# A change to a kernel

A Trainium2 kernel in raw Bass. Each change is traced through the code before it is run; then its result is given, and at the end why.

## The inputs

From the reference program:

~~~python
kernel_name = 'mk_seq_postln_d2_jaxref_r8_0b02cb'
~~~

The reference program's inputs, by name, type and shape:

~~~text
L0_attn_x: float32 [32, 256, 128]
L0_attn_W_in: float32 [256, 128]
L0_attn_conv_w: float32 [128, 4]
L0_attn_conv_b: float32 [128]
L0_attn_W_dt: float32 [128, 128]
L0_attn_b_dt: float32 [128]
L0_attn_A_log: float32 [128, 16]
L0_attn_Bp: float32 [128, 16]
L0_attn_Cp: float32 [128, 16]
L0_attn_Dp: float32 [128]
L0_attn_W_out: float32 [128, 128]
L0_ffn_w1_w: float32 [512, 128]
L0_ffn_w1_s: float32 [512]
L0_ffn_w2_w: float32 [512, 128]
L0_ffn_w2_s: float32 [512]
L0_ffn_h1_w: float32 [512, 512]
L0_ffn_h1_s: float32 [512]
L0_ffn_h2_w: float32 [512, 512]
L0_ffn_h2_s: float32 [512]
L0_ffn_w3_w: float32 [128, 512]
L0_ffn_w3_s: float32 [128]
L1_attn_Wq: float32 [128, 1024]
L1_attn_Wk: float32 [128, 1024]
L1_attn_Wv: float32 [128, 1024]
L1_attn_W_pre_th: float32 [16, 16]
L1_attn_W_post_th: float32 [16, 16]
L1_attn_mem_k: float32 [16, 4, 64]
L1_attn_mem_v: float32 [16, 4, 64]
L1_attn_head_scale_params: float32 [1, 16, 1, 1]
L1_attn_Wg: float32 [128, 1024]
L1_attn_bg: float32 [1024]
L1_attn_Wo: float32 [1024, 128]
L1_ffn_w1_w: float32 [512, 128]
L1_ffn_w1_s: float32 [512]
L1_ffn_w2_w: float32 [512, 128]
L1_ffn_w2_s: float32 [512]
L1_ffn_h1_w: float32 [512, 512]
L1_ffn_h1_s: float32 [512]
L1_ffn_h2_w: float32 [512, 512]
L1_ffn_h2_s: float32 [512]
L1_ffn_w3_w: float32 [128, 512]
L1_ffn_w3_s: float32 [128]
~~~

## The kernel

This version passes the check below. Parts that the changes do not touch are left out, as marked.

~~~python
from contextlib import ExitStack
import numpy as np
import concourse.bass as bass
from concourse import mybir
F32 = mybir.dt.float32
ALU = mybir.AluOpType
ACT = mybir.ActivationFunctionType
AXIS = mybir.AxisListType
P = 128
SEQS, SEQ = 32, 256
STATES, TAPS = 16, 4
HID = 512
HC = HID // P
HEADS, DH, MEM, TOPK = 16, 64, 4, 64
INNER = HEADS * DH
IC = INNER // P
# ... lines 17 to 41 left out
    def sem(self, name):
        return self.ctx.enter_context(self.nc.semaphore(name))
# ... lines 44 to 68 left out
class Norm:
# ... lines 70 to 88 left out
    def act_root(self, act, k):
        k += self.base
        act.wait_ge(self.varied, k + 1)
        act.activation(self.var[:], self.right[:, 0:2], ACT.Identity, bias=self.eps[:]).then_inc(self.lifted, 1)
# ... lines 93 to 110 left out
def scale_hidden(dve, w, rows, scaled):
    for n, k in enumerate(("h1", "h2")):
        by_out = rows[:, 2 + n, :].unsqueeze(1).to_broadcast([P, HC, HID])
        dve.tensor_tensor(w[k][:], w[k][:], by_out, ALU.mult).then_inc(scaled, 1)
class Ffn:
    def __init__(self, room, banks):
        self.banks, self.base = banks, SEQS
        shapes = {"w1": [P, HID], "w2": [P, HID], "h1": [P, HC, HID], "h2": [P, HC, HID], "w3": [P, HID], "s3": [P, 1]}
        self.w = {k: room.sb("w_f1" + k, shape) for k, shape in shapes.items()}
        self.w3c, self.cen3 = room.sb("f1_w3c", [P, HC, P]), room.sb("f1_cen3", [P, P])
# ... lines 121 to 125 left out
    def hidden(self, room):
        self.a, self.b = room.sb("f1_a", [P, HC, SEQ]), room.sb("f1_b", [P, HC, SEQ])
# ... lines 128 to 130 left out
    def pe_fold(self, pe, bank):
        for c in range(HC):
# ... lines 133 to 156 left out
    def pe_hidden(self, pe, layer, m, src, made, ready=None):
        o = self.banks[m // 2]
        for c in range(HC):
            if ready and c % 2 == 0:
                pe.wait_ge(ready[0], ready[1] + c // 2 + 1)
            last = pe.matmul(o[:, (m % 2) * SEQ:(m % 2 + 1) * SEQ], self.w[layer][:, c, m * P:(m + 1) * P], src[:, c, :],
                             start=c == 0, stop=c == HC - 1)
# ... lines 164 to 179 left out
    def pe_w3(self, pe, k):
        k += self.base
        o = self.banks[0]
        for c in range(HC):
# ... lines 184 to 186 left out
class WideNorm:
    def __init__(self, room, sems, name, bank, meanmat, eps):
        self.bank, self.meanmat, self.eps = bank, meanmat, eps
# ... lines 190 to 214 left out
    def act_log(self, act, k):
# ... lines 216 to 218 left out
        act.activation(self.t[:], self.bank[:, SEQ:2 * SEQ], ACT.Ln, bias=self.eps[:]).then_inc(self.root.logged, 1)
# ... lines 220 to 237 left out
class Feed:
    def __init__(self, room, sems, banks):
        self.A, self.B, self.C, self.D, self.E = banks
        shapes = {"w1": [P, HID], "w2": [P, HID], "h1": [P, HC, HID], "h2": [P, HC, HID], "w3": [P, HID], "rows": [P, 4, HID],
                  "s3": [P, 1]}
        self.w = {k: room.sb("w_f0" + k, shape) for k, shape in shapes.items()}
        self.w3c, self.cen3 = room.sb("w3c", [P, HC, P]), room.sb("cen3", [P, P])
        self.a, self.b, self.c = (room.sb(f"f0_{n}", [P, HC, SEQ]) for n in ("a", "b", "c"))
# ... lines 246 to 282 left out
    def pe_hidden(self, pe, layer, m, o, src, made):
        for c in range(HC):
            last = pe.matmul(o[:, (m % 2) * SEQ:(m % 2 + 1) * SEQ], self.w[layer][:, c, m * P:(m + 1) * P], src[:, c, :],
                             start=c == 0, stop=c == HC - 1)
# ... lines 287 to 311 left out
    def pe_w3(self, pe, n, o):
        for c in range(HC):
            if c % 2 == 0:
                pe.wait_ge(self.h2_kept, 2 * n + c // 2 + 1)
            last = pe.matmul(o[:, 0:SEQ], self.w3c[:, c, :], self.c[:, c, :], start=c == 0, stop=c == HC - 1)
# ... lines 317 to 416 left out
        pool.wait_ge(self.k_squared, 4 * b + 2 * t + 2)
        pool.tensor_scalar(self.k_sq[t][:], self.k_sq[t][:], NORM_EPS ** 2, 1.0, ALU.max, ALU.mult).then_inc(self.k_clipped, 1)
    def k_step(self, pool, b, t):
        self.k_root.pool_step(pool, 2 * b + t, self.k_sq[t][:], self.rk[t][:], self.k_t[t][:])
    def first_square(self, act, t, f):
        act.wait_ge(self.k_made, 2 * t + f + 1)
        if t:
            act.wait_ge(self.k_squared, f + 1)
        act.activation(self.sq[:, f, :], self.FRONT[f][:], ACT.Square).then_inc(self.first_squared, 1)
    def first_sum(self, dve, t, f):
        dve.wait_ge(self.first_squared, 2 * t + f + 1)
        dve.tensor_reduce(self.k_sq[t][:, 8 * f:8 * f + 8], self.sq[:, f, :].rearrange("p (h d) -> p h d", d=DH), AXIS.X,
                          ALU.add).then_inc(self.k_squared, 1)
    def first_scale(self, dve, t):
        dve.wait_ge(self.k_root.stepped, Root.STEPS * (t + 1))
        for f in range(2):
            by_head = self.rk[t][:, 8 * f:8 * f + 8].unsqueeze(2).to_broadcast([P, 8, DH])
            dve.tensor_tensor(self.ktok[t][:, f * 512:(f + 1) * 512].rearrange("p (h d) -> p h d", d=DH),
                              self.FRONT[f][:].rearrange("p (h d) -> p h d", d=DH), by_head, ALU.mult).then_inc(self.k_scaled, 1)
    def q_step(self, pool, b):
        self.q_root.pool_step(pool, b, self.q_sq[:], self.rq[:], self.q_t[:])
    def q_clip(self, dve, b):
        dve.wait_ge(self.q_turned, b + 1)
        dve.tensor_scalar(self.q_sq[:], self.Q_TURN[:, 0:2 * HEADS], NORM_EPS ** 2, None, ALU.max).then_inc(self.q_clipped, 1)
class Shared:
    def __init__(self, nc, ctx, d):
        room = self.room = Room(nc, ctx)
        self.d = d
        self.bank = [ctx.enter_context(nc.psum_tensor(f"bank{i}", [P, 512], F32)) for i in range(8)]
        self.x_mid = nc.dram_tensor("x_mid", [P, SEQS * SEQ], F32).ap()
        self.scan_in, self.weights0_in, self.weights1_in = room.sem("scan_in"), room.sem("weights0_in"), room.sem("weights1_in")
        self.ident, self.meanmat = room.sb("w_ident", [P, P]), room.sb("w_meanmat", [P, P])
        self.wq, self.wk, self.wv, self.wg = (room.sb(n, [P, INNER]) for n in ("w_wq", "w_wk", "w_wv", "w_wg"))
        self.wo = room.sb("w_wo", [P, IC, P])
        self.esel, self.stack = room.sb("w_esel", [P, IC, 32]), room.sb("w_stack", [P, HEADS])
        self.cenmat, self.eps = room.sb("w_cenmat", [P, P]), room.sb("eps", [P, 1])
        self.mask = room.sb("w_mask", [P, 3, 2 * QG])
        self.hv = room.sb("w_hv", [P, 2 * IC])
        self.mk = room.sb("w_mk", [HEADS * MEM, 2 * DH])
        bank = self.bank
        self.f1 = Ffn(room, (bank[2], bank[7]))
        self.front = Front(self, room, room, (bank[0], bank[1], bank[5]))
        self.pre, self.post = room.sb("pre", [P, P]), room.sb("post", [P, P])
        self.hh, self.wo_mean, self.mkv = room.sb("hh", [P, 2 * IC]), room.sb("wo_mean", [P, IC]), room.sb("mkv", [KM, 4])
        self.mk_root = Root(room, "mk")
        self.mk_stage, self.memk_ready, self.wo_ready = room.sem("mk_stage"), room.sem("memk_ready"), room.sem("wo_ready")
        self.cleared, self.mixes_in, self.pre_ready = room.sem("cleared"), room.sem("mixes_in"), room.sem("pre_ready")
        self.mid_out = room.sems("mid_out", 2)
        self.mixed_end = [room.sem(f"mixer_{e}_end") for e in ("pe", "act", "dve", "pool")]
    def load_block1(self, queue):
        parts = {"wq": self.wq, "wk": self.wk, "wv": self.wv, "wg": self.wg, "wo": self.wo, "esel": self.esel,
                 "mask": self.mask, "hv": self.hv, "mk": self.mk, "stack": self.stack}
        for name, t in parts.items():
            queue.dma_start(t[:], self.d[name]).then_inc(self.weights1_in, 16)
        self.f1.load(queue, self.d, self.weights1_in)
    WEIGHTS1 = 16 * (10 + Ffn.LOADS + 1)
def mixer_phase(nc, sh, ctx):
    d, bank, ident = sh.d, sh.bank, sh.ident
    sems, room = sh.room, Room(nc, ctx)
    w_in, w_res, w_dt, w_out = (room.sb("w_" + n, [P, P]) for n in ("w_inT", "w_resT", "w_dtT", "w_out"))
    vec, ssm, cenmat, eps = room.sb("w_vec", [P, 7]), room.sb("w_ssm", [P, 3 * STATES]), sh.cenmat, sh.eps
    f1_rows = room.sb("w_f1rows", [P, 4, HID])
    FBANK = bank[0]
    f0 = sh.f0 = Feed(room, sems, bank[3:8])
    f1, front, mkv, mk_root = sh.f1, sh.front, sh.mkv, sh.mk_root
    SCAN0, WEIGHTS0 = 16 * 9, 16 * Feed.LOADS
    conv_b, b_dt, Dp = vec[:, 4:5], vec[:, 5:6], vec[:, 6:7]
    w_outc = room.sb("w_outc", [P, P])
    neg_a, bc = room.sb("neg_a", [P, STATES]), room.sb("bc", [P, STATES])
    NX, ND, NH = 4, 20, 4
    x_in = room.sbs("x_in", [P, SEQ], NX)
    xp, taps = room.sbs("xp", [P, 4 + SEQ], 2), room.sbs("taps", [P, SEQ], 2)
    xc, delta, dx, y = (room.sbs(n, [P, SEQ], 2) for n in ("xc", "delta", "dx", "y"))
    sres = room.sbs("sres", [P, SEQ], 3)
    va, e_, u, err, lu, rl = (room.sb("sp_" + n, [P, SEQ]) for n in ("va", "e", "u", "err", "lu", "rl"))
    dA, hs = room.sbs("dA", [P, SEQ], ND), room.sbs("hs", [P, SEQ], NH)
    z = room.sb("z", [P, SEQ])
    x_a, x_b = room.sbs("x_a", [P, SEQ], 3), room.sbs("x_b", [P, SEQ], 2)
    na = sh.na = WideNorm(room, sems, "na", bank[1], sh.meanmat, eps)
    nb = sh.nb = WideNorm(room, sems, "nb", bank[2], sh.meanmat, eps)
# ... lines 497 to 502 stand in the diff
    absed, rectified, exped, logged = (sems.sem(n) for n in ("absed", "rectified", "sp_exped", "sp_logged"))
    plus_made, erred, parted, dx_made = (sems.sem(n) for n in ("plus_made", "erred", "parted", "dx_made"))
    delta_made, y_begun = sems.sem("delta_made"), sems.sem("y_begun")
    decayed, scanned, summed, z_made = (sems.sem(n) for n in ("decayed", "scanned", "summed", "z_made"))
    PERIODS, FOLD, LATE = SEQS + 5, 4, 13
# ... lines 508 to 514 stand in the diff
    def seq(b):
        return 0 <= b < SEQS
    def sync(sp):
        for name, t in (("w_inT", w_in), ("ident", ident), ("vec", vec), ("ssm", ssm), ("w_resT", w_res), ("w_dtT", w_dt),
                        ("w_out", w_out), ("cenmat", cenmat), ("meanmat", sh.meanmat)):
            sp.dma_start(t[:], d[name]).then_inc(sh.scan_in, 16)
        for p in range(-1, PERIODS):
            for b in ([0, 1] if p == -1 else [p + 2]):
                if not seq(b):
                    continue
                if b >= NX:
                    sp.wait_ge(na.centred, b - NX + 1)
                sp.dma_start(x_in[b % NX][:], d["xT"][:, b * SEQ:(b + 1) * SEQ]).then_inc(x_loaded[b % NX], 16)
                if b == 0:
                    f0.load(sp, d, sh.weights0_in)
            if p == 1:
                sh.load_block1(sp)
                sp.dma_start(f1_rows[:], d["f1rows"]).then_inc(sh.weights1_in, 16)
            if p == 2:
                sp.wait_ge(sh.cleared, 1)
                for q in range(QG):
                    s = slice(q * HEADS, (q + 1) * HEADS)
                    sp.dma_start(sh.pre[s, s], d["preT"]).then_inc(sh.mixes_in, 16)
                    sp.dma_start(sh.post[s, s], d["postT"]).then_inc(sh.mixes_in, 16)
            if p == 8:
                sp.wait_ge(sh.mid_out[0], 16)
                sp.dma_start(front.xb[0][:, MEM:], sh.x_mid[:, 0:SEQ]).then_inc(front.x_loaded[0], 16)
            if seq(p - 5):
                b = p - 5
                sp.wait_ge(nb.normed, b + 1)
                sp.dma_start(sh.x_mid[:, b * SEQ:(b + 1) * SEQ], x_b[b % 2][:]).then_inc(sh.mid_out[b % 2], 16)
    def tensor(pe):
# ... lines 547 to 555 stand in the diff
        pe.wait_ge(out_ready, 1)
        for p in range(PERIODS):
            f, o, n, m, l = p, p - 2, p - 3, p - 4, p - 5
            if p == FOLD:
                pe.wait_ge(const_made, 3)
                for c in range(HC):
                    last = pe.matmul(bank[2][:, c * P:(c + 1) * P], f0.w["w3"][:, c * P:(c + 1) * P], f0.cen3[:], start=True,
                                     stop=True)
# ... lines 564 to 569 stand in the diff
                f0.pe_w1(pe, n, 1, x_a[n % 3][:])
            if p == MEM_KEYS:
                pe.wait_ge(rectified, SEQS)
                pe.wait_ge(sh.mk_stage, 4)
                pe.transpose(bank[0][:, 0:KM], sh.mk[:], ident[0:KM, 0:KM]).then_inc(sh.mk_stage, 1)
            if p == MEM_KEYS + 1:
                pe.wait_ge(sh.memk_ready, 2)
                f1.pe_fold(pe, bank[0])
            if p == KEYS_A:
                pe.wait_ge(f1.folded, 2)
                front.k_piece(pe, 0, 0, 0)
                front.k_piece(pe, 0, 0, 1)
            if p == LAST:
                front.q_piece(pe, 0, 0)
                front.q_piece(pe, 0, 1)
                front.k_turn(pe, 0, 1, 0)
            if seq(l):
                if l == 0:
                    pe.wait_ge(w3_ready, 1)
                if l:
                    pe.wait_ge(nb.normed, l)
                f0.pe_w3(pe, l, nb.bank).then_inc(nb.centred, 1)
            if p == LAST:
                front.k_turn(pe, 0, 1, 1)
            if p == KEYS_B:
                front.k_piece(pe, 0, 1, 0)
                front.k_piece(pe, 0, 1, 1)
            for k in range(HC):
                if seq(m):
                    f0.pe_h2(pe, m, k)
                if p == KEYS_B and k >= 2:
                    front.k_turn(pe, 0, 0, k - 2)
                if k == VAR_B and seq(l):
                    nb.pe_var(pe, l)
                if k == W2 and seq(n):
                    f0.pe_w2(pe, n, 0, x_a[n % 3][:])
                    f0.pe_w2(pe, n, 1, x_a[n % 3][:])
                if k == OUT_A and seq(o):
                    pe.wait_ge(z_made, o + 1)
                    if o:
                        pe.wait_ge(na.normed, o)
                    pe.matmul(na.bank[:, 0:SEQ], w_outc[:], z[:], start=True, stop=False)
# ... lines 612 to 621 stand in the diff
                    pe.wait_ge(f0.scaled, 4)
                if seq(n):
                    f0.pe_h1(pe, n, k)
        for c2 in range(2, IC // 2):
            front.q_sum(pe, 0, c2 - 2)
            front.q_piece(pe, 0, c2)
        front.q_sum(pe, 0, IC // 2 - 2)
        front.q_sum(pe, 0, IC // 2 - 1)
        front.q_turn(pe, 0)
        pe.wait_ge(nb.normed, SEQS)
        pe.sem_inc(sh.mixed_end[0], 1)
    def scalar(act):
        act.wait_ge(sh.scan_in, SCAN0)
        act.preload_act_table_set(EXP_LN)
        act.activation(neg_a[:], ssm[:, 0:STATES], ACT.Exp).then_inc(a_made, 1)
        act.wait_ge(const_made, 1)
        act.wait_ge(eps_set, 1)
        def decay(b, s):
            j = b * STATES + s
            if s == 0:
                act.wait_ge(delta_made, b + 1)
            if j >= ND:
                act.wait_ge(scanned, j - ND + 1)
# ... lines 645 to 650 stand in the diff
            act.activation(taps[g % 2][:], FBANK[:, 0:SEQ], ACT.Copy, scale=vec[:, TAPS - 1:TAPS]).then_inc(conved, 1)
        spread(0)
        for p in range(PERIODS):
            f, s_, o, n, m, l = p, p - 1, p - 2, p - 3, p - 4, p - 5
            if seq(f) or seq(n):
                act.preload_act_table_set(SILU)
            if seq(f):
                act.wait_ge(tapped, (TAPS - 1) * (f + 1))
                if f >= 2:
                    act.wait_ge(dx_made, f - 1)
# ... lines 661 to 666 stand in the diff
                f0.act_silu(act, n, 1)
            act.preload_act_table_set(EXP_LN)
            if p == LAST:
                for c2 in range(2):
                    front.q_keep(act, 0, c2)
                front.k_keep(act, 0, 1, 0)
            if p == LAST:
                front.k_keep(act, 0, 1, 1)
            if p == MEM_SUM:
                act.wait_ge(sh.weights1_in, sh.WEIGHTS1)
                act.activation(front.sq[0:KM, 0, 0:DH], sh.mk[:, 0:DH], ACT.Square).then_inc(sh.mk_stage, 1)
            if p == MEM_SUM + 2:
                act.wait_ge(sh.mk_stage, 3)
                mk_root.act_guess(act, 0, mkv[:, 1:2], mkv[:, 3:4], mkv[:, 2:3])
            if p == MEM_KEYS + 1:
                act.wait_ge(f1.folded, 1)
                act.activation(f1.w3c[:].rearrange("p c n -> p (c n)"), bank[0][:], ACT.Copy).then_inc(f1.folded, 1)
            for s in range(STATES):
                if seq(s_):
                    decay(s_, s)
                if s == SPREAD and seq(p + 1):
# ... lines 688 to 697 stand in the diff
                        act.wait_ge(erred, f)
                    act.activation(e_[:], va[:], ACT.Exp, scale=-1.0).then_inc(exped, 1)
                if s == BEGIN and seq(f):
                    act.wait_ge(xc_made, f + 1)
                    if f >= 2:
                        act.wait_ge(z_made, f - 1)
                    act.activation(y[f % 2][:], xc[f % 2][:], ACT.Copy, scale=Dp).then_inc(y_begun, 1)
                if s == SQUARE_B and seq(l):
                    nb.act_square_added(act, l)
                if s == LOG_B and seq(l):
                    nb.act_log(act, l)
                if s == LOG_B + 1 and seq(l):
                    nb.act_guess(act, l)
                if s == LOG_B + 2 and seq(l):
                    nb.act_guess2(act, l)
                if s == SQUARE_A and seq(o):
                    na.act_square(act, o)
                if s == LOG_SP and seq(f):
                    act.wait_ge(plus_made, f + 1)
                    act.activation(lu[:], u[:], ACT.Ln).then_inc(logged, 1)
                if s == LOG_A and seq(o):
                    na.act_log(act, o)
                if s == LOG_A + 1 and seq(o):
                    na.act_guess(act, o)
                if s == LOG_A + 2 and seq(o):
                    na.act_guess2(act, o)
            if p == KEYS_A:
                for f in range(2):
                    front.first_square(act, 0, f)
                front.k_guess(act, 0, 0)
            if p == KEYS_B:
                for f in range(2):
                    front.first_square(act, 1, f)
                front.k_guess(act, 0, 1)
                for f in range(2):
                    front.k_keep(act, 0, 0, f)
            if seq(m):
                act.preload_act_table_set(GELU)
                f0.act_h2(act, m, 0, nb.centred)
                f0.act_h2(act, m, 1, nb.centred)
            if seq(n):
                if not seq(m):
                    act.preload_act_table_set(GELU)
                f0.act_h1(act, n, 0)
                f0.act_h1(act, n, 1)
        for c2 in range(2, IC // 2):
            front.q_keep(act, 0, c2)
        front.qn_keep(act, 0)
        front.q_guess(act, 0)
        act.wait_ge(nb.normed, SEQS)
        act.sem_inc(sh.mixed_end[1], 1)
    def vector(dve):
        dve.wait_ge(sh.scan_in, SCAN0)
        dve.wait_ge(a_made, 1)
        dve.tensor_scalar(neg_a[:], neg_a[:], -1.0, None, ALU.mult).then_inc(const_made, 1)
        dve.tensor_tensor(bc[:], ssm[:, STATES:2 * STATES], ssm[:, 2 * STATES:3 * STATES], ALU.mult).then_inc(const_made, 1)
        dve.wait_ge(out_folded, 1)
        dve.tensor_copy(w_outc[:], bank[1][:, 0:P]).then_inc(out_ready, 1)
        dve.wait_ge(const_made, 2)
        def tap(g, k):
            if k == 0:
                dve.wait_ge(conved, g + 1)
                if g < 2:
                    dve.wait_ge(padded, 1)
            else:
                dve.wait_ge(tapped, (TAPS - 1) * g + k)
            dve.scalar_tensor_tensor(out=taps[g % 2][:], in0=xp[g % 2][:, 1 + k:1 + k + SEQ], scalar=vec[:, k:k + 1],
                                     in1=taps[g % 2][:], op0=ALU.mult, op1=ALU.add).then_inc(tapped, 1)
        def scan(b, s):
            j = b * STATES + s
            if s == 0:
                dve.wait_ge(dx_made, b + 1)
            dve.wait_ge(decayed, j + 1)
            if j >= NH:
                dve.wait_ge(summed, j - NH + 1)
            dve.tensor_tensor_scan(hs[j % NH][:], dA[j % ND][:], dx[b % 2][:], 0.0, ALU.mult, ALU.add).then_inc(scanned, 1)
        def add_up(b, s):
            j = b * STATES + s
            dve.wait_ge(scanned, j + 1)
            if s == 0:
# ... lines 778 to 815 left out
        for p in range(PERIODS):
# ... lines 817 to 825 left out
            for t in range(STATES):
# ... lines 827 to 865 left out
                if t == PLUS + 2 and seq(f):
                    dve.wait_ge(erred, f + 1)
                    dve.wait_ge(rectified, f + 1)
                    dve.tensor_tensor(err[:], rl[:], err[:], ALU.subtract).then_inc(parted, 1)
# ... lines 870 to 893 left out
                if t == DELTA + 1 and seq(f):
# ... lines 895 to 898 left out
                    dve.tensor_tensor(dx[f % 2][:], delta[f % 2][:], xc[f % 2][:], ALU.mult).then_inc(dx_made, 1)
                for k in range(TAPS - 1):
                    if t == TAP_AT[k] and seq(p + 1):
# ... lines 902 to 930 left out
def attention_phase(nc, sh, ctx, out):
    d, bank, front = sh.d, sh.bank, sh.front
    sems, room = sh.room, Room(nc, ctx)
# ... lines 934 to 1096 left out
    def seq(b):
        return 0 <= b < SEQS
# ... lines 1099 to 1158 left out
    def tensor(pe):
# ... lines 1160 to 1264 left out
        for p in range(-1, PERIODS):
            for t in range(BEATS):
# ... lines 1267 to 1298 left out
                for m in range(HC):
# ... lines 1300 to 1323 left out
    def scalar(act):
# ... lines 1325 to 1343 left out
        def exps(b, i, pair):
# ... lines 1345 to 1353 left out
            for j in (2 * pair, 2 * pair + 1):
                one = scores(b, QUAD[i][j])
                act.activation(one, one, ACT.Exp, bias=peak[k % 2][:, j:j + 1], accum_out=total[k % 4][:, j:j + 1]).then_inc(e_made, 1)
# ... lines 1357 to 1403 left out
        def g_keep(b, c2):
            act.wait_ge(g_made, IC // 2 * b + c2 + 1)
            for c in range(2):
                cc = 2 * c2 + c
                last = act.activation(gate[:, cc, :], FRONT[c2 % 2][:, c * SEQ:(c + 1) * SEQ], ACT.Tanh,
                                      bias=hh[:, IC + cc:IC + cc + 1], scale=0.5)
# ... lines 1410 to 1757 left out
def lay_out(i):
# ... lines 1759 to 1761 left out
    w_in = np.asarray(i["L0_attn_W_in"])
    a["w_inT"], a["w_resT"] = as_is(w_in[:P].T), as_is(w_in[P:].T)
# ... lines 1764 to 1768 left out
    for b in (0, 1):
        f = lambda n: np.asarray(i[f"L{b}_ffn_{n}"])
        a[f"f{b}w1"], a[f"f{b}w2"] = as_is(f("w1_w").T), as_is(f("w2_w").T)
        for n in ("h1", "h2"):
            a[f"f{b}{n}"] = as_is(f(n + "_w").T.reshape(HC, P, HID).transpose(1, 0, 2))
# ... lines 1774 to 1813 left out
~~~

## The check

Each version is built for the chip and then run in the instruction-level simulator with its race detector on. The run must end, and the outputs must be finite and agree with the reference within bounds. A version can fail by a data race, a semaphore race, a deadlock, NaN or inf, wrong values, a read of memory that it has not written, or a refusal by the build. The simulator fills memory that was never written with NaN and refuses most reads of bytes that still belong to an earlier tile.

## Change 1, to the kernel above

~~~diff
--- before.py
+++ after.py
@@ -497,6 +497,7 @@
     nb.cen, nb.added = room.sb("nb_cen", [P, SEQ]), sems.sem("nb_added")
     x_loaded = sems.sems("x_loaded", NX)
     eps_set, padded, projected, tapped = (sems.sem(n) for n in ("eps_set", "padded", "projected", "tapped"))
+    res_made = sems.sem("res_made")
     out_folded, out_ready, w3_folded, w3_ready = (sems.sem(n) for n in ("out_folded", "out_ready", "w3_folded", "w3_ready"))
     a_made, const_made = sems.sem("a_made"), sems.sem("const_made")
     conved, xc_made, sres_made, dt_made = (sems.sem(n) for n in ("conved", "xc_made", "sres_made", "dt_made"))
@@ -508,7 +509,7 @@
     ABS, BEGIN, LOG_B, SQUARE_A, LOG_SP, LOG_A = 7, 8, 1, 6, 9, 9
     Z, PLUS, MISS_B, GATE, MISS_A, DELTA = 1, 7, 2, 1, 10, 12
     VAR_B, DT, W2, OUT_A, VAR_A = 0, 0, 0, 2, 0
-    PROJECT, SPREAD, TAP_AT = 1, 12, (13, 14, 15)
+    SPREAD, TAP_AT = 5, (6, 7, 8)
     MEM_SUM, MEM_KEYS, KEYS_A, KEYS_B, LAST = 10, SEQS, SEQS + 2, SEQS + 3, SEQS + 4
     SUMS, SCALE_A, SCALE_B = 4, 7, 12
     ADD_B, SQUARE_B = 0, 0
@@ -547,9 +548,8 @@
         def project(g):
             pe.wait_ge(x_loaded[g % NX], 16 * (g // NX + 1))
             if g:
-                pe.wait_ge(rectified, g)
-            pe.matmul(FBANK[:, 0:SEQ], w_in[:], x_in[g % NX][:], start=True, stop=True)
-            pe.matmul(FBANK[:, SEQ:2 * SEQ], w_res[:], x_in[g % NX][:], start=True, stop=True).then_inc(projected, 1)
+                pe.wait_ge(conved, g)
+            pe.matmul(FBANK[:, 0:SEQ], w_in[:], x_in[g % NX][:], start=True, stop=True).then_inc(projected, 1)
         pe.wait_ge(sh.scan_in, SCAN0)
         project(0)
         pe.matmul(bank[1][:, 0:P], w_out[:], cenmat[:], start=True, stop=True).then_inc(out_folded, 1)
@@ -564,6 +564,11 @@
                 last.then_inc(w3_folded, 1)
             if n == 0:
                 pe.wait_ge(f0.scaled, 2)
+            if seq(f):
+                pe.wait_ge(conved, f + 1)
+                if f:
+                    pe.wait_ge(rectified, f)
+                pe.matmul(FBANK[:, SEQ:2 * SEQ], w_res[:], x_in[f % NX][:], start=True, stop=True).then_inc(res_made, 1)
             if seq(n):
                 pe.wait_ge(na.normed, n + 1)
                 f0.pe_w1(pe, n, 0, x_a[n % 3][:])
@@ -612,10 +617,10 @@
                     pe.matmul(na.bank[:, 0:SEQ], cenmat[:], x_in[o % NX][:], start=False, stop=True).then_inc(na.centred, 1)
                 if k == DT and seq(f):
                     pe.wait_ge(sres_made, f + 1)
-                    pe.matmul(FBANK[:, 0:SEQ], w_dt[:], xc[f % 2][:], start=True, stop=True).then_inc(dt_made, 1)
+                    if seq(f + 1):
+                        project(f + 1)
+                    pe.matmul(FBANK[:, SEQ:2 * SEQ], w_dt[:], xc[f % 2][:], start=True, stop=True).then_inc(dt_made, 1)
             for k in range(HC):
-                if k == PROJECT and seq(p + 1):
-                    project(p + 1)
                 if k == VAR_A and seq(o):
                     na.pe_var(pe, o)
                 if n == 0 and k == 0:
@@ -645,6 +650,8 @@
             act.activation(dA[j % ND][:], delta[b % 2][:], ACT.Exp, scale=neg_a[:, s:s + 1]).then_inc(decayed, 1)
         def spread(g):
             act.wait_ge(projected, g + 1)
+            if g:
+                act.wait_ge(dt_made, g)
             if g >= 2:
                 act.wait_ge(tapped, (TAPS - 1) * (g - 1))
             act.activation(xp[g % 2][:, 4:], FBANK[:, 0:SEQ], ACT.Copy)
@@ -661,6 +668,7 @@
                 if f >= 3:
                     act.wait_ge(z_made, f - 2)
                 act.activation(xc[f % 2][:], taps[f % 2][:], ACT.Silu, bias=conv_b).then_inc(xc_made, 1)
+                act.wait_ge(res_made, f + 1)
                 act.activation(sres[f % 3][:], FBANK[:, SEQ:2 * SEQ], ACT.Silu).then_inc(sres_made, 1)
             if seq(n):
                 f0.act_silu(act, n, 0)
@@ -688,10 +696,10 @@
                     spread(p + 1)
                 if s == ABS and seq(f):
                     act.wait_ge(dt_made, f + 1)
-                    act.activation(va[:], FBANK[:, 0:SEQ], ACT.Abs, bias=b_dt).then_inc(absed, 1)
+                    act.activation(va[:], FBANK[:, SEQ:2 * SEQ], ACT.Abs, bias=b_dt).then_inc(absed, 1)
                     if f:
                         act.wait_ge(delta_made, f)
-                    act.activation(rl[:], FBANK[:, 0:SEQ], ACT.Relu, bias=b_dt).then_inc(rectified, 1)
+                    act.activation(rl[:], FBANK[:, SEQ:2 * SEQ], ACT.Relu, bias=b_dt).then_inc(rectified, 1)
                 if s == ABS + 1 and seq(f):
                     act.wait_ge(absed, f + 1)
                     if f:
~~~

### Trace

1. The hunks in order.
- A new semaphore `res_made` is added.
- `PROJECT` is removed. `SPREAD` goes from 12 to 5 and `TAP_AT` from (13, 14, 15) to (6, 7, 8).
- `project(g)` waits on `conved` instead of `rectified`, writes only `FBANK[:, 0:SEQ]` and increments `projected`.
- A new PE block at the period start writes `FBANK[:, SEQ:2 * SEQ]` with `w_res` and increments `res_made`.
- `project(f + 1)` moves to k == DT of the first k loop, and the `w_dt` product moves to the second half of FBANK. The old call in the second k loop is gone.
- `spread(g)` also waits `dt_made >= g`.
- ACT waits `res_made` before the `sres` Silu.
- Abs and Relu read the second half of bank 0.

2. Trip p=0 on PE. Before the loop, `project(0)` writes columns 0:256 and makes projected=1. ACT `spread(0)` waits projected 1, reads those columns twice and makes conved=1 on the second read. At p=0, PE waits `conved, 1` and writes columns 256:512 with x_in[0], making res_made=1. ACT, after tapped 3, writes xc[0], waits res_made 1, reads columns 256:512 and makes sres_made=1. PE waits sres_made 1 and runs `project(1)`: x_loaded[1] at 16, conved 1, projected=2. It then writes dt into columns 256:512, making dt_made=1. The values reach the readers under the right columns: taps from the first half, sres and then Abs/Relu from the second.

3. Is the first half free when `project(f + 1)` overwrites it? Its readers are the two Copy activations of `spread(f)`. Only the second increments `conved`, but the Trainium skill's PSUM page calls the ScalarE queue strict FIFO, so the second does not begin ahead of the first. An overlap of the first one's tail is also covered, because PE has waited for sres_made f+1, two later ACT reads down the queue. `pe.wait_ge(conved, g)` closes this.

4. Is the second half free at each write? At f=5, res writes after `rectified >= 5`, meaning the Relu of f=4 has completed. The Abs of f=4 stands ahead of it, and exped for f=4 also follows it. The dt write at f=5 follows sres_made 6, so the res value has been consumed. At f=0 there is no earlier rectified read, hence `if f`.

5. Can PE write bank 0 while ACT reads any part of it? Collisions go by bank and quadrant, so column halves give no protection. PE writes three times per period.
- Res(f): conved f+1 says spread(f) is over, and rectified f says the previous Relu is over. ACT's next bank 0 read waits res_made f+1. No overlap.
- Project(f+1) and dt(f): sres_made f+1 says the sres read is over. ACT's next bank 0 read is spread(f+1) at s=5. Its projected f+2 alone would let it start while the dt product is still writing the bank, but the added `act.wait_ge(dt_made, g)` with g=f+1 requires the dt product to be complete.
- Abs and Relu at s=7 wait dt_made f+1. PE's next bank 0 write is res(f+1), behind conved f+2 and rectified f+1.

The pairs alternate cleanly.

6. Does `start=True` on one half disturb the other? It clears has_written bits over the whole bank, not data. Each bank 0 product here is a single matmul with start and stop true, so no group is open across another. The spread data survives the dt write.

7. SBUF reuse under the earlier taps. spread(g) overwrites xp[g%2] and taps[g%2]. For g=6 it waits tapped 15, which is 3 for each of g=0..4, so the last DVE user of slot 0 (g=4) is done. The Silu that read taps[0] for g=4 ran at p=4 and its completion is implied: PE's dt(4) waited sres_made 5, and ACT has since waited dt_made. The taps of g=p+1 at t=6..8 touch slot (p+1)%2, while Silu(p) read slot p%2. The Silu at p+1 waits tapped 3(p+2), met at t=8 of period p.

8. x_in[f%4] is read by res at period f, later than before. Its load was awaited on PE by `project(f)`. The reload for b=f+4 waits `na.centred, f+1`, incremented by PE at period f+2 after res(f) in the same queue. Matmuls complete in program order, so the reload is ordered. xc[f%2] is read by dt after sres_made, which follows xc_made in the same queue.

9. Deadlock at a middle period p=10. PE start waits conved 11 and rectified 10, both from ACT period 9 (s=5 and s=7). ACT start waits tapped 33 (DVE period 9, t=8), then res_made 11, which PE gives before w1. PE reaches k=0: h2 products from period 9's Gelu, `nb.pe_var` from SQUARE_B at s=0, w2, then sres_made 11. None of the printed waits needs ACT at s=5 or beyond. Project(11) needs x_loaded[3]; that load is issued in SP period 9 behind na.centred 8, from PE period 9 (o=7). ACT s=5 needs projected 12, dt_made 11 and tapped 30, all available. Its decays there need scanned up to 16·9+5−19=130, a scan of the preceding sequence. DVE at t=6 waits conved 12 from ACT s=5. If scan 6 stands ahead of that tap, it needs from ACT only the decay at s=6, which follows spread without waiting for that tap. No cycle shows.

10. First-period constants. At p=3, PE waits `f0.scaled, 2` before res, so ACT's sres(3) now waits for the scaling. Could the scaling depend on sres(3)? `scale_hidden` reads only w and rows, and the place of its call is left out. Already in the old order, `f0.act_silu(act, n, 0)` stood before the s loop and consumed w1, so scaling could not depend on the ACT loop of p=3. Only sres(3) itself is newly ahead, and the printed consumer that early is PE's DT.

11. The ends. At p=31, seq(32) is false, so there is no project or spread, dt(31) still runs, and rectified reaches 32. `project` is called 32 times, as is res. At p=32 the transpose into bank 0 waits `rectified, SEQS`, the last FBANK read; `spread(31)` is ahead of it on ACT. The front pieces in bank 0 come at p=34 and later.

12. Hidden DVE lines could name `PROJECT` or read FBANK; those lines are left out. The printed softplus parts (`rl`, `err`, `u`) are SBUF tiles, and the old release of FBANK waited only for ACT's `rectified`. Operands stay legal: f32 matmul of 256 columns into half of one bank, and ScalarE reads from PSUM. `res_made` has one incrementer and one waiter, so no semaphore race arises.

13. Weighing: no fault was reached. The riskiest new access is spread(f+1) reading bank 0 beside PE's dt write into the other half of that bank. The line `act.wait_ge(dt_made, g)` orders it, and `pe.wait_ge(conved, f + 1)` with `pe.wait_ge(rectified, f)` orders the reverse direction. The remaining risk is a cycle through left-out DVE or Pool waits. The forecast is a pass.

Verdict before the run: it passes the check (chance of passing: 87 in 100).

### Result

The version passed the check.

## Why change 1 passed

A near version failed with a data race:

~~~text
PsumBankConflict: PSUM bank conflict (core 0): PE WRITE(bank0) and the earlier Activation READ(bank0) both use PSUM bank 0, partitions 0-31, and nothing orders them: the earlier instruction is Activation instruction #3 and engine PE is only synchronized with Activation instructions through #1.
Prior Instruction I-2400 : ACT Activation out=[dt.float32@taps0_set:[[256, 128], [1, 256]]] in=[dt.float32@bank0_set:[[512, 128], [1, 256]], 0, dt.float32@w_vec_set+3:[[7, 128], [1, 1]], 0] func=ActivationFunctionType.Copy  update:S[conved]++1
[cut]
~~~

From that version to this one:

~~~diff
--- before.py
+++ after.py
@@ -510,5 +510,5 @@
     Z, PLUS, MISS_B, GATE, MISS_A, DELTA = 1, 7, 2, 1, 10, 12
     VAR_B, DT, W2, OUT_A, VAR_A = 0, 0, 0, 2, 0
-    PROJECT, SPREAD, TAP_AT = 1, 5, (6, 7, 8)
+    SPREAD, TAP_AT = 5, (6, 7, 8)
     MEM_SUM, MEM_KEYS, KEYS_A, KEYS_B, LAST = 10, SEQS, SEQS + 2, SEQS + 3, SEQS + 4
     SUMS, SCALE_A, SCALE_B = 4, 7, 12
@@ -566,4 +566,5 @@
                 pe.wait_ge(f0.scaled, 2)
             if seq(f):
+                pe.wait_ge(conved, f + 1)
                 if f:
                     pe.wait_ge(rectified, f)
@@ -604,6 +605,4 @@
                 if p == KEYS_B and k >= 2:
                     front.k_turn(pe, 0, 0, k - 2)
-                if k == PROJECT and seq(p + 1):
-                    project(p + 1)
                 if k == VAR_B and seq(l):
                     nb.pe_var(pe, l)
@@ -619,8 +618,8 @@
                 if k == DT and seq(f):
                     pe.wait_ge(sres_made, f + 1)
+                    if seq(f + 1):
+                        project(f + 1)
                     pe.matmul(FBANK[:, SEQ:2 * SEQ], w_dt[:], xc[f % 2][:], start=True, stop=True).then_inc(dt_made, 1)
             for k in range(HC):
-                if k == PROJECT - HC and seq(p + 1):
-                    project(p + 1)
                 if k == VAR_A and seq(o):
                     na.pe_var(pe, o)
@@ -652,4 +651,6 @@
         def spread(g):
             act.wait_ge(projected, g + 1)
+            if g:
+                act.wait_ge(dt_made, g)
             if g >= 2:
                 act.wait_ge(tapped, (TAPS - 1) * (g - 1))
~~~

The tightest place is the first trip. `spread(0)` reads bank 0 twice on ACT, while PE's next bank 0 write is the `w_res` product at `p` = 0. It goes into the other half, but the Trainium skill counts collisions by bank and quadrant, so the halves give no cover.

The added `pe.wait_ge(conved, f + 1)` orders the write, because the second Copy of `spread(0)` makes `conved` 1. `pe.wait_ge(rectified, f)` stands under `if f:` and does nothing at `f` = 0.

The near version lacks that wait. Its message names the Copy into `taps0` as Activation #3 and says PE is synchronized only through #1. By the printed order #1 is the Exp into `neg_a`, reached through `a_made`, the DVE copy and `out_ready`. The PE write is likely the first `w_res` product, because `project(1)` waits `conved` and the `w_dt` product waits `sres_made`. For `f` ≥ 1, `rectified` at `f` comes after `spread(f)` in the ACT queue, so only the first trip was open.

This version also puts `project(f + 1)` ahead of the `w_dt` product, so `projected` no longer implies that product is done. `act.wait_ge(dt_made, g)` restores the order. Removing that line: not run.

On a chip. No chip run of this version is shown, and a pass in the simulator leaves that open.

The trace in hindsight. The forecast was right. Step 5 decided it, with step 2 for the first trip: each PE write to bank 0 is paired with the ACT read before it, by bank and not by column.

Step 3 is false in a side remark, "two later ACT reads down the queue". For `f` ≥ 1 the bank 0 reads after `spread(f)` are Abs, Relu and then sres, so sres is the third; for `f` = 0 it is the first. The closing line `pe.wait_ge(conved, g)` is unaffected.

Steps 9, 10 and 12 leaned on left-out DVE lines. The pass settles the doubts about a cycle and about a hidden use of `PROJECT`.

To carry over. When a PSUM bank's two halves get separate producers, pair every PE write with the last read of the whole bank by the other engine. Check the first trip apart, where a wait under `if f:` is absent and only a line such as `pe.wait_ge(conved, f + 1)` orders the write.
